# A change to a kernel

A Trainium2 kernel in raw Bass. Each change is traced through the code before it is run; then its result is given, and at the end why.

## The inputs

From the reference program:

~~~python
kernel_name = 'mk_conv_seq_d4_conv_nchw512_r4_7381de'
~~~

The reference program's inputs, by name, type and shape:

~~~text
x: float32 [16, 128, 16, 16]
L0_conv_w1: float32 [16, 256]
L0_conv_b1: float32 [16]
L0_conv_w2: float32 [128, 16]
L0_conv_b2: float32 [128]
L1_conv_reduce_w: float32 [64, 128]
L1_conv_reduce_b: float32 [64]
L1_conv_dw_w: float32 [64, 1, 3, 3]
L1_conv_dw_b: float32 [64]
L1_conv_bn_gamma: float32 [64]
L1_conv_bn_beta: float32 [64]
L1_conv_bn_mean: float32 [64]
L1_conv_bn_var: float32 [64]
L1_conv_gate_w1: float32 [8, 64]
L1_conv_gate_b1: float32 [8]
L1_conv_gate_w2: float32 [64, 8]
L1_conv_gate_b2: float32 [64]
L1_conv_temperature: float32 [8, 1, 1]
L1_conv_post_w: float32 [128, 128]
L1_conv_post_b: float32 [128]
L2_conv_gamma: float32 [128]
L2_conv_beta: float32 [128]
L2_conv_w_qkv: float32 [384, 128]
L2_conv_b_qkv: float32 [384]
L2_conv_w_proj: float32 [128, 128]
L2_conv_b_proj: float32 [128]
L3_conv_Wq: float32 [128, 128, 3, 3]
L3_conv_Wk: float32 [128, 128, 3, 3]
L3_conv_Wv: float32 [128, 128, 3, 3]
L3_conv_Wc: float32 [128, 128, 3, 3]
L3_conv_gamma: float32 [128]
L3_conv_beta: float32 [128]
~~~

## The kernel

This version passes the check below. Parts that the changes do not touch are left out, as marked.

~~~python
from contextlib import ExitStack
import numpy as np
import concourse.bass as bass
from concourse import mybir
N, C, H, W = 16, 128, 16, 16
HW = H * W
PAIRS = N // 2
PX = 2 * HW
P = 128
CH = HW // P
HID0 = 2 * C // 16
MID = C // 2
HID1 = MID // 8
HEADS = 8
DH = C // HEADS
SLOT = 32
QUADS = HEADS * SLOT // P
TAPS = 9
PW = W + 2
MIXES = 4
# ... lines 21 to 24 left out
HT = W // 2
GC = C // 32
GPX = P // N
BATCH = 4
BATCHES = HW // GPX // BATCH
L2_SCALE = DH ** -0.5
L3_SCALE = float(1.0 / np.sqrt(np.float32(C)))
FAR = -1e30
# ... lines 33 to 50 stand in the diff
    last = len(both) - 1
    copied = {done[2 * w]: w for w in range(3) if done[2 * w] is not None}
    summed = {min(done[2 * w] + 1, last): w for w in range(3) if done[2 * w] is not None}
    joined = {min(done[2 * w + 1] + 1, last): w for w in range(3) if done[2 * w + 1] is not None}
# ... lines 55 to 64 stand in the diff
F32R = mybir.dt.float32r
ALU = mybir.AluOpType
ACT = mybir.ActivationFunctionType
X = mybir.AxisListType.X
XY = mybir.AxisListType.XY
# ... lines 70 to 85 left out
def program(nc, x, small, convs, out):
    with ExitStack() as ctx:
# ... lines 88 to 111 left out
        o0 = sb("o0", [P, 2, HW])
        diff0 = sb("diff0", [P, 2, HW])
        sum_o0 = sb("sum_o0", [P, 2])
        sum_x = sb("sum_x", [P, 2])
        hid0 = sb("hid0", [HID0, 2])
        z0 = sb("z0", [P, 2])
        z0p = sb("z0p", [P, 2])
        se = sb("se", [P, 2])
        x1 = sb("x1", [P, 2, HW])
        red = sb("red", [P, H + 2, PW])
        xr = sb("xr", [P, HW])
# ... lines 123 to 126 left out
        rn = sb("rn", [P, 1])
# ... lines 128 to 130 left out
        ab = xh_ab[:, HW:2 * HW].rearrange("p (r f) -> p r f", r=2)
        x_t = sb("x_t", [P, 2, CH, C])
        xh_t = sb("xh_t", [P, CH, P])
        att0 = sb("att0", [P, 2, C])
        x_junk = sb("x_junk", [P, 2, HW])
        hid1 = sb("hid1", [2 * HID1, 1])
        z1 = sb("z1", [P, 1])
# ... lines 138 to 145 left out
        att1 = sb("att1", [P, P])
# ... lines 147 to 149 left out
        even = sb("even", [P, HW])
        dwa = even[:, :].rearrange("p (h w) -> p h w", w=W)
        filt = sb("filt", [P, HW])
        sq_junk = filt
        post_att = sb("post_att", [P, C])
        x2 = sb("x2", [P, 2, HW])
# ... lines 156 to 159 left out
        gvar = sb("gvar", [P, 2])
        grstd = sb("grstd", [P, 2])
# ... lines 162 to 164 left out
        xn = sb("xn", [P, 2, HW])
# ... lines 166 to 173 left out
        prob = sb("prob", [P, 2, 4, CH, HW])
# ... lines 175 to 181 left out
        windows = sb("windows", [P, 2, MIXES, H, HT])
        win_0 = sb("win_0", [P, 2, MIXES, 2, H + 2, HT], F32R)
        win_1 = sb("win_1", [P, 2, MIXES, 2, H + 2, HT], F32R)
        win_hi = [w[:, 0, :, :, :, :] for w in (win_0, win_1)]
        win_lo = [w[:, 1, :, :, :, :] for w in (win_0, win_1)]
        first = sb("first", [P, 2, HW])
# ... lines 188 to 217 left out
        bank = [ctx.enter_context(nc.psum_tensor(f"bank{n}", [P, 512], F32)) for n in range(8)]
        FRONT = (0, 1)
        S_BANK = 2
        ST_BANK = (3, 4)
        O_BANK = 5
        S2_BANK = 6
        CONV = 7
# ... lines 225 to 255 left out
        st_done, st_exp, pv_done, den_done, h_scaled = sem("st_done"), sem("st_exp"), sem("pv_done"), sem("den_done"), sem("h_scaled")
        o2_copied, ot_done, x2_res_done = sem("o2_copied"), sem("ot_done"), sem("x2_res_done")
        ht_done, ht_copied, proj_done, x3_done = sem("ht_done"), sem("ht_copied"), sem("proj_done"), sem("x3_done")
        x3_kept = sem("x3_kept")
        win_done, win_high, win_low = sem("win_done"), sem("win_high"), sem("win_low")
        group_done, first_copied, first_summed = sem("group_done"), sem("first_copied"), sem("first_summed")
        join_chain, joined = sem("join_chain"), sem("joined")
# ... lines 263 to 268 left out
        last_conv, last_chain, x3_back_in = sem("last_conv"), sem("last_chain"), sem("x3_back_in")
        y_done, y_stored = sem("y_done"), sem("y_stored")
        def tiled(t):
            return t[:, :].rearrange("p (t n x) -> p n t x", n=N, x=GPX)
# ... lines 273 to 279 stand in the diff
        def conv_steps(kind, j, cj, s):
            if cj is None:
                return []
            if isinstance(j, int) and j == PAIRS - 1:
                now = EVENTS_LAST[kind]
            else:
                now = EVENTS[kind]
            steps = [(cj - 1, EVENTS[kind][s + SLOTS])] if s + SLOTS in EVENTS[kind] and not (isinstance(cj, int) and cj == 0) else []
            return steps + ([(cj, now[s])] if s in now else [])
        def make_windows(dve, src, dst):
            even, odd = src[:, :, :, 0:W:2], src[:, :, :, 1:W:2]
            dve.tensor_scalar(dst[:, 0, :, :, 0:1], odd[:, :, :, 0:1], -1.0, None, ALU.mult)
            dve.tensor_tensor(dst[:, 0, :, :, 1:HT], odd[:, :, :, 0:HT - 1], odd[:, :, :, 1:HT], ALU.subtract)
            half = dve.tensor_tensor(dst[:, 1, :, :, :], even, odd, ALU.add)
            dve.tensor_tensor(dst[:, 2, :, :, :], odd, even, ALU.subtract)
            dve.tensor_copy(dst[:, 3, :, :, HT - 1:HT], even[:, :, :, HT - 1:HT])
            return half, dve.tensor_tensor(dst[:, 3, :, :, 0:HT - 1], even[:, :, :, 0:HT - 1], even[:, :, :, 1:HT],
                                           ALU.subtract)
        def halves(t):
            return t[:, :, :].rearrange("p m (e k) -> p m e k", e=2)
        def after(eng, s, value):
            if not (isinstance(value, int) and value <= 0):
                eng.wait_ge(s, value)
# ... lines 303 to 306 left out
        def _(sp):
# ... lines 308 to 320 left out
            def store_x3(j):
                sp.wait_ge(x3_done, 2 * j + 2)
# ... lines 323 to 343 left out
        def _(pool):
            pool.memset(pow_half[:, :], -0.5).then_inc(pool_set, 1)
            pool.memset(red[:, :, :], 0.0).then_inc(pool_set, 1)
# ... lines 347 to 352 left out
            def mix_weights(k):
# ... lines 354 to 358 left out
                pool.tensor_tensor(u2, u1, g[1], ALU.subtract).then_inc(w_mixed, 1)
# ... lines 360 to 369 left out
            def stage(what, i):
                if what == "diff0":
                    pool.wait_ge(o0_scaled, 2 * i + 2)
                    pool.wait_ge(x_loaded, 16 * i + 16)
                    pool.tensor_tensor(diff0[:, :, :], x_in[:, :, :], o0[:, :, :], ALU.subtract).then_inc(diff0_done, 1)
                if what == "rn":
                    pool.wait_ge(n2m_done, i + 1)
                    pool.tensor_tensor(rn[:, :], n2m[:, :], pow_half[:, 0:1], ALU.pow).then_inc(rn_done, 1)
                if what == "squares":
                    pool.wait_ge(ab_copied, i + 1)
                    pool.tensor_tensor(b_signed[:, :], ab[:, 1, :], c("sign_b").to_broadcast([P, P]),
                                       ALU.mult).then_inc(b_signed_done, 1)
                    pool.tensor_tensor(ab_sq[:, :, :], ab[:, :, :], ab[:, :, :], ALU.mult).then_inc(squares_done, 1)
                    pool.tensor_tensor(a_times_b[:, :], ab[:, 0, :], ab[:, 1, :], ALU.mult).then_inc(squares_done, 1)
                if what == "grstd":
                    pool.wait_ge(gvar_done, i + 1)
                    pool.tensor_tensor(grstd[:, :], gvar[:, :], pow_half[:, 0:2], ALU.pow).then_inc(grstd_done, 1)
            def residual(i):
                pool.wait_ge(x2_done, 2 * i + 2)
                after(pool, x3_done, 2 * i)
                pool.tensor_tensor(x2_res[:, :, :].rearrange("p m x -> p (m x)"),
# ... lines 391 to 399 stand in the diff
            def slots(j, late=None, early=None, cj=None):
# ... lines 401 to 407 stand in the diff
                        weights_low(2, w_hi[:, 2, :], w_lo[:, 2, :])
                    for k, w in conv_steps(1, j, cj, s):
                        first_sum(k, w)
                    for what, i in parts(POOL_SLOTS, s, early, late):
# ... lines 412 to 416 left out
            for s in range(SLOTS):
                for what, i in parts(POOL_SLOTS, s, 0, None):
                    stage(what, i)
            weights_low(0, w_hi[:, 0, :], w_lo[:, 0, :])
            for s in range(SLOTS):
                for what, i in parts(POOL_SLOTS, s, 1, 0):
# ... lines 423 to 427 left out
            pool.wait_ge(vec_set, 6)
            slots(0, 1, 2)
            slots(1, 2, 3, 0)
            with pool.Fori(4, PAIRS) as i:
                slots(i - 2, i - 1, i, i - 3)
            slots(PAIRS - 2, PAIRS - 1, None, PAIRS - 3)
            slots(PAIRS - 1, None, None, PAIRS - 2)
            first_sum(PAIRS - 2, 2)
            pool.wait_ge(pv_done, 2 * QUADS * PAIRS)
            mix_weights(3)
            weights_low(3, w3_hi, w3_lo)
            for w in range(2):
                first_sum(PAIRS - 1, w)
            for b in range(BATCHES):
# ... lines 442 to 448 left out
                if b == UNITS // UNITS_V[0]:
                    first_sum(PAIRS - 1, 2)
# ... lines 451 to 453 left out
            def low_half(i, s, h):
                pool.wait_ge(last_high, 4 * i + 2 * s + h + 1)
                for m in range(2):
                    ins = pool.tensor_tensor(win_lo[s][:, 2 * h:2 * h + 2, m, 1:H + 1, :],
# ... lines 458 to 468 left out
        def _(act):
            def split_weights(k, hi):
                act.wait_ge(w_mixed, 3 * k + 3)
                act.activation(w_mix, w_mix, ACT.Copy, scale=0.5).then_inc(w_halved, 1)
                act.activation(hi[:, 2 * KC:].rearrange("p (x c) -> p x c", x=2),
                               w_stage[:, :].rearrange("p (x c) -> p x c", x=3)[:, 0:3:2, :],
                               ACT.Copy).then_inc(w_split_hi, 1)
                act.wait_ge(w_halved, k + 1)
                act.activation(hi[:, 0:2 * KC], w_mix, ACT.Copy).then_inc(w_split_hi, 1)
            def values(i):
                act.wait_ge(v_done, i + 1)
                act.activation(v_t[:, :, :, :, :].rearrange("p m k h w -> p (m k h) w")[:, :, 0:DH],
                               bank[S_BANK][:, :].rearrange("p (n d) -> p n d", d=DH), ACT.Copy).then_inc(v_copied, 1)
            def ones_rows(i):
                for q in range(QUADS):
                    act.wait_ge(qk_low, 4 * i + QUADS + q + 1)
# ... lines 485 to 496 stand in the diff
            def stage(what, i):
                if what == "xt":
                    act.wait_ge(xt_done, i + 1)
                    act.activation(x_t[:, :, :, :].rearrange("p m k c -> p (m k c)"), bank[0][:, :],
                                   ACT.Copy).then_inc(xt_copied, 1)
                if what == "sum_x":
                    act.wait_ge(x_loaded, 16 * i + 16)
                    for m in range(2):
                        ins = act.activation(x_junk[:, m, :], x_in[:, m, :], ACT.Copy, accum_out=sum_x[:, m:m + 1])
                    ins.then_inc(sum_x_done, 1)
                if what == "att0":
                    act.wait_ge(e_min_done, i + 1)
                    for m in range(2):
                        act.activation(att0[:, m, :], bank[0][:, m * C:(m + 1) * C], ACT.Exp, bias=e_min[:, m:m + 1],
                                       scale=-1.0, accum_out=att0_sum[:, m:m + 1]).then_inc(att0_exp, 1)
                if what == "att0t":
                    act.wait_ge(att0t_done, i + 1)
                    act.activation(att0_t[:, :, :], bank[0][:, 2 * C:4 * C], ACT.Copy).then_inc(att0t_copied, 1)
                if what == "o0":
# ... lines 516 to 518 left out
                    for m in range(2):
                        act.activation(o0[:, m, :], bank[0][:, m * HW:(m + 1) * HW], ACT.Identity,
                                       scale=att0_inv[:, m:m + 1], accum_out=sum_o0[:, m:m + 1]).then_inc(o0_scaled, 1)
                if what == "hid0":
                    act.wait_ge(hid0_done, i + 1)
                    act.activation(hid0[:, :], bank[0][0:HID0, 0:2], ACT.Relu, bias=c("b1", HID0),
                                   scale=1.0 / HW).then_inc(hid0_relu, 1)
                if what == "z0":
                    act.wait_ge(z0_done, i + 1)
                    act.activation(z0[:, :], bank[0][:, 2:4], ACT.Exp, bias=neg_b2[:, :], scale=-1.0).then_inc(z0_exp, 1)
# ... lines 529 to 533 left out
                if what == "xr":
                    act.wait_ge(dw_tap, TAPS * i + TAPS)
                    act.activation(xr[:, :], even[:, :], ACT.Relu, bias=bn_shift[:, :],
                                   scale=bn_scale[:, :], accum_out=sum_xr[:, :]).then_inc(xr_done, 1)
                    act.wait_ge(xr_done, i + 1)
                    act.activation(sq_junk[:, :], xr[:, :], ACT.Square, accum_out=n2[:, :]).then_inc(n2_done, 1)
                if what == "hid1":
                    act.wait_ge(hid1_done, i + 1)
                    act.activation(hid1[:, :], bank[1][0:2 * HID1, HW:HW + 1], ACT.Relu, bias=c("gb1", 2 * HID1),
                                   scale=1.0 / HW).then_inc(hid1_relu, 1)
                if what == "z1":
                    act.wait_ge(z1_done, i + 1)
                    act.activation(z1[:, :], bank[1][:, HW + 1:HW + 2], ACT.Exp, bias=neg_gb2[:, :],
                                   scale=-1.0).then_inc(z1_exp, 1)
                if what == "ab":
                    act.wait_ge(dft_done, i + 1)
                    act.activation(ab[:, :, :], bank[1][:, HW:HW + 2 * P], ACT.Copy).then_inc(ab_copied, 1)
                if what == "even":
                    act.wait_ge(even_done, i + 1)
                    act.activation(even[:, :], bank[1][:, 0:HW], ACT.Copy).then_inc(even_copied, 1)
# ... lines 554 to 557 left out
                if what == "filt":
                    act.wait_ge(filt_done, i + 1)
                    act.wait_ge(z1_chain, 3 * i + 3)
                    act.activation(filt[:, :], bank[1][:, HW:2 * HW], ACT.Identity, scale=fscale[:, :]).then_inc(filt_scaled, 1)
            def o2_copy(j, g):
                act.wait_ge(pv_done, 2 * QUADS * j + g + 1)
                after(act, ot_done, 2 * j + g // QUADS)
                act.activation(o2[:, g % QUADS, :], bank[O_BANK][:, g % QUADS * HW:(g % QUADS + 1) * HW],
                               ACT.Copy).then_inc(o2_copied, 1)
            def h_copy(j, m):
                act.wait_ge(ht_done, 2 * j + m + 1)
                act.activation(h_c[:, m, :], bank[h_bank(m)][:, 0:HW], ACT.Copy).then_inc(ht_copied, 1)
            def qk_high_parts(i, what):
                for q in range(QUADS):
                    if what == "q":
                        act.wait_ge(qk_done, 4 * i + q + 1)
                        act.activation(q_hm[:, q, :], bank[FRONT[q]][:, :], ACT.Identity, bias=bq_lo[:, q:q + 1],
                                       scale=c("lo_rows")).then_inc(qk_high, 1)
                    else:
                        act.wait_ge(qk_done, 4 * i + QUADS + q + 1)
                        act.activation(k_hi[:, q, :], bank[ST_BANK[q]][:, :], ACT.Identity,
                                       bias=c("bk")[:, q:q + 1]).then_inc(qk_high, 1)
            def slots(j, late=None, early=None, cj=None):
                for s in range(SLOTS):
                    n = s - HEADS
                    before = not (isinstance(j, int) and j == 0)
                    if s == V_SLOT:
                        values(j)
                    if s == HEADS_SLOT and before:
                        h_copy(j - 1, 1)
                    if s == ONES_SLOT:
# ... lines 589 to 611 stand in the diff
                    qk_high_parts(late, "q")
# ... lines 613 to 620 stand in the diff
            act.wait_ge(vec_set, 5)
            act.wait_ge(pool_set, 7)
            for s in range(SLOTS):
                for what, i in parts(ACT_SLOTS, s, 0, None):
                    stage(what, i)
            split_weights(0, w_hi[:, 0, :])
            for s in range(SLOTS):
                for what, i in parts(ACT_SLOTS, s, 1, 0):
# ... lines 629 to 632 left out
            qk_high_parts(0, "k")
            slots(0, 1, 2)
            slots(1, 2, 3, 0)
            with act.Fori(4, PAIRS) as i:
                slots(i - 2, i - 1, i, i - 3)
# ... lines 638 to 644 stand in the diff
            first_copy(PAIRS - 1, 1)
            def v3t_copy(b):
                act.wait_ge(v3t_done, b + 1)
                if b >= 2:
                    act.wait_ge(virt_done, b - 1)
                act.activation(v3_t[:, b % 2, :, :], bank[2 + b % 2][:, :], ACT.Copy).then_inc(v3t_copied, 1)
            for b in range(BATCHES + 2):
                if b < BATCHES:
# ... lines 653 to 655 left out
                    for g in range(BATCH):
                        act.activation(att3[b % 2][:, g * P:(g + 1) * P], logit3[b % 2][:, g * P:(g + 1) * P], ACT.Exp,
# ... lines 658 to 661 left out
                if b == UNITS // UNITS_V[0]:
                    first_copy(PAIRS - 1, 2)
                a = b - 2
                if a >= 0:
                    act.wait_ge(att3t_done, a + 1)
                    act.activation(att3_t[:, batch(a)], bank[4 + a % 2][:, :], ACT.Copy).then_inc(att3t_copied, 1)
            for b in range(2, BATCHES + 1):
                if b < BATCHES:
                    v3t_copy(b)
                for a in (0, 1) if b == 2 else (b - 1,):
# ... lines 672 to 674 left out
                    act.activation(virt[:, batch(a)], bank[6 + a % 2][:, :], ACT.Copy).then_inc(virt_copied, 1)
                    act.activation(sq3[a % 2], bank[6 + a % 2][:, :], ACT.Square).then_inc(sq3_done, 1)
            def last_inputs(i, s):
# ... lines 678 to 680 left out
                for m in range(2):
                    n = 4 * i + 2 * s + m
                    act.activation(act3[s][:, m, :, :].rearrange("p h (t e) -> p h e t", e=2),
                                   tiled(virt)[:, bass.ds(n, 1), :, :].rearrange("p n (h e) t -> p (n h) e t", e=2),
                                   ACT.Relu, bias=lb[:, bass.ds(n, 1)], scale=la[:, bass.ds(n, 1)]).then_inc(act3_done, 1)
# ... lines 686 to 698 left out
        def _(dve):
# ... lines 700 to 705 left out
            dve.tensor_tensor(bn_shift[:, :], c("dw_b"), c("bn_mean"), ALU.subtract).then_inc(vec_pre, 1)
# ... lines 707 to 712 left out
            dve.tensor_tensor(proj_bias[:, :], bank[CONV][:, 0:1], c("bproj"), ALU.add).then_inc(vec_set, 1)
            dve.wait_ge(vec_set, 6)
            def stage(what, i):
# ... lines 716 to 722 left out
                if what == "se":
                    dve.wait_ge(z0_exp, i + 1)
                    dve.tensor_scalar(z0p[:, :], z0[:, :], 1.0, None, ALU.add).then_inc(z0_chain, 1)
                    dve.wait_ge(z0_chain, 2 * i + 1)
                    dve.reciprocal(se[:, :], z0p[:, :]).then_inc(z0_chain, 1)
# ... lines 728 to 749 left out
                if what == "xh":
                    dve.wait_ge(rn_done, i + 1)
                    dve.tensor_scalar(xh, xr[:, :], rn[:, :], None, ALU.mult).then_inc(xh_done, 1)
                    dve.wait_ge(n2m_done, i + 1)
                    dve.tensor_tensor(nrm[:, :], n2m[:, :], rn[:, :], ALU.mult).then_inc(xh_done, 1)
# ... lines 755 to 757 left out
                if what == "gate":
                    dve.wait_ge(z1_exp, i + 1)
                    dve.tensor_scalar(z1p[:, :], z1[:, :], 1.0, None, ALU.add).then_inc(z1_chain, 1)
# ... lines 761 to 772 left out
                if what == "att1_n":
# ... lines 774 to 776 left out
                    dve.tensor_scalar(att1_n[:, :], att1[:, :], att1_inv[:, :], None, ALU.mult).then_inc(att1_chain, 1)
# ... lines 778 to 781 left out
                if what == "x2":
# ... lines 783 to 788 left out
                    for m in range(2):
                        dve.wait_ge(x2_done, 2 * i + m + 1)
                        dve.bn_stats(stats[:, m, :], x2[:, m, :]).then_inc(gn_chain, 1)
# ... lines 792 to 797 left out
                if what == "gvar":
# ... lines 799 to 803 left out
                    dve.tensor_tensor(gm2[:, :], gmv[:, :, 1], gm2[:, :], ALU.subtract).then_inc(gn_chain, 1)
                    dve.wait_ge(gn_chain, 7 * i + 7)
                    dve.tensor_scalar(gvar[:, :], gm2[:, :], 1e-5, None, ALU.add).then_inc(gvar_done, 1)
                if what == "xn":
                    dve.wait_ge(grstd_done, i + 1)
                    dve.tensor_scalar(ga[:, :], grstd[:, :], c("gn_gamma"), None, ALU.mult).then_inc(xn_done, 1)
# ... lines 810 to 817 left out
            def qk_low_parts(i, what, quads=range(QUADS)):
                for q in quads:
                    if what == "q":
                        dve.wait_ge(qk_high, 4 * i + q + 1)
                        dve.scalar_tensor_tensor(q_hl[:, q, :], bank[FRONT[q]][:, :], c("bq")[:, q:q + 1],
                                                 q_hm[:, q, :].bitcast(F32), ALU.add, ALU.subtract).then_inc(qk_low, 1)
                    else:
                        dve.wait_ge(qk_high, 4 * i + QUADS + q + 1)
                        dve.scalar_tensor_tensor(k_lo[:, q, :], bank[ST_BANK[q]][:, :], c("bk")[:, q:q + 1],
                                                 k_hi[:, q, :].bitcast(F32), ALU.add, ALU.subtract).then_inc(qk_low, 1)
            def join_max(j, m):
                dve.wait_ge(maxt_done, 2 * j + m + 1)
                if m:
                    dve.wait_ge(st_done, 2 * HEADS * j + HEADS)
# ... lines 832 to 834 left out
            def row_max(j, n):
                m, h = n // HEADS, n % HEADS
                dve.wait_ge(s_done, 2 * HEADS * j + n + 1)
# ... lines 838 to 841 left out
            def normalise(j, m):
# ... lines 843 to 846 left out
                dve.tensor_tensor(h_t[:, :, :].rearrange("p k (h d) -> p (k h) d", d=DH), out_h[:, :, 0:DH],
                                  den2[:, :, :].rearrange("p k h -> p (k h)").unsqueeze(2)
                                  .to_broadcast([P, CH * HEADS, DH]), ALU.mult).then_inc(h_scaled, 1)
            def add_x2(j, m):
                dve.wait_ge(proj_done, 2 * j + m + 1)
                dve.wait_ge(x2_res_done, j + 1)
                after(dve, x3_kept, 16 * j)
                dve.tensor_tensor(x3_pair[:, m, :], bank[h_bank(m)][:, HW:2 * HW], x2_res[:, m, :],
                                  ALU.add).then_inc(x3_done, 1)
            def make_window(j, m):
                dve.wait_ge(x3_done, 2 * j + m + 1)
                after(dve, win_low, 2 * j)
# ... lines 859 to 867 stand in the diff
                dve.wait_ge(first_summed, 3 * j + w + 1)
                dve.wait_ge(group_done, GROUPS * j + 2 * w + 2)
                dve.tensor_tensor(first[:, 1, :], first[:, 1, :], second[:, 0:HW], ALU.subtract).then_inc(join_chain, 1)
                for e in range(2):
                    if e:
                        dve.wait_ge(join_chain, 3 * j + w + 1)
                    ins = dve.tensor_tensor(out[:, :, :, e, :], first[:, e, :].rearrange("p (n h t) -> p n h t", n=2, t=HT),
                                            second[:, e * HW:(e + 1) * HW].rearrange("p (n h t) -> p n h t", n=2, t=HT),
                                            (ALU.add, ALU.subtract)[e])
                ins.then_inc(joined, 1)
# ... lines 878 to 883 stand in the diff
                        row_max(j, s)
                    if s in K_LOW_SLOTS:
                        qk_low_parts(j, "k", (K_LOW_SLOTS.index(s),))
                    if s in WINDOW_SLOTS and before:
# ... lines 888 to 901 stand in the diff
                    qk_low_parts(late, "q")
                normalise(j, 1)
            dve.wait_ge(pool_set, 7)
            for s in range(SLOTS):
# ... lines 906 to 910 left out
            qk_low_parts(0, "q")
            slots(0, 1, 2)
            slots(1, 2, 3, 0)
            with dve.Fori(4, PAIRS) as i:
# ... lines 915 to 926 stand in the diff
            mask = c("mask3").unsqueeze(1).to_broadcast([P, BATCH, P])
            for b in range(BATCHES + 1):
                if b < BATCHES:
                    dve.wait_ge(dot3_done, b + 1)
# ... lines 931 to 943 left out
                if b == BATCHES - 1:
                    join(PAIRS - 1, 2)
# ... lines 946 to 957 left out
            dve.scalar_tensor_tensor(var3[:, :], tmv3[:, 1, :], 1e-5, tm3[:, :], ALU.add, ALU.subtract).then_inc(var3_done, 1)
# ... lines 959 to 978 left out
            def last_join(i, s):
# ... lines 980 to 985 left out
                dve.tensor_tensor(partial3[1], partial3[0], m2, ALU.subtract).then_inc(last_chain, 1)
# ... lines 987 to 990 left out
                dve.tensor_tensor(px[1], view(partial3[1]), view(m3), ALU.subtract).then_inc(last_chain, 1)
# ... lines 992 to 1011 left out
        def _(pe):
            mm, tr = pe.matmul, pe.transpose
            ident = c("ident")
            def product(w, slot, dst, g, k):
                hi, lo = (w_hi[:, w, :], w_lo[:, w, :]) if w < 3 else (w3_hi, w3_lo)
                mix, row = 2 * (g % 2) + k // KH, k % KH
                o = POS[mix] * KC + row * C
                hi, lo = hi[:, o:o + C], lo[:, o:o + C]
                x_hi, x_lo = [t[slot][:, mix, :, row:row + H, :] for t in (win_hi, win_lo)]
                dst = dst[:, k // KH * HW:(k // KH + 1) * HW]
                mm(dst, hi, x_hi, start=(row == 0), stop=False)
                mm(dst, hi, x_lo, start=False, stop=False)
                return mm(dst, lo, x_hi, start=False, stop=(row == KH - 1))
            def stage(what, i):
# ... lines 1026 to 1056 left out
                if what == "z0":
                    pe.wait_ge(hid0_relu, i + 1)
                    mm(bank[0][:, 2:4], c("w2", HID0), hid0[:, :], start=True, stop=True).then_inc(z0_done, 1)
# ... lines 1060 to 1071 left out
                if what == "z1":
                    pe.wait_ge(hid1_relu, i + 1)
                    mm(bank[1][:, HW + 1:HW + 2], c("gw2", 2 * HID1), hid1[:, :], start=True, stop=True).then_inc(z1_done, 1)
# ... lines 1075 to 1088 left out
                if what == "dot1":
# ... lines 1090 to 1092 left out
                    mm(bank[1][:, HW:HW + P], ab[:, 1, :], b_signed[:, :], start=False, stop=True).then_inc(dot1_done, 1)
                if what == "even":
                    pe.wait_ge(logit1_done, i + 1)
                    mm(bank[1][:, 0:HW], ab[:, 0, :], c("even_a"), start=True, stop=False)
                    mm(bank[1][:, 0:HW], ab[:, 1, :], c("even_b"), start=False, stop=True).then_inc(even_done, 1)
# ... lines 1098 to 1107 left out
                if what == "y1":
                    pe.wait_ge(patt_copied, i + 1)
                    pe.wait_ge(z0_exp, i + 1 if isinstance(i, int) and i == PAIRS - 1 else i + 2)
# ... lines 1111 to 1139 left out
            def scores(j, n):
# ... lines 1141 to 1143 left out
                if s_before(n):
                    pe.wait_ge(s_max, 2 * HEADS * j + s_before(n))
# ... lines 1146 to 1164 left out
            def scores_t_pair(j, n):
# ... lines 1166 to 1168 left out
                if n:
                    pe.wait_ge(st_exp, 2 * HEADS * j + n)
                else:
                    pe.wait_ge(k_rows, 2 * j + 2)
                for k in range(CH):
                    key = slice(m * HW + k * P, m * HW + (k + 1) * P)
                    for low in range(2):
                        for h in (n % HEADS, n % HEADS + 1):
# ... lines 1177 to 1182 left out
                            if low and k == CH - 1:
                                ins.then_inc(st_done, 1)
            def maxima_t(j, m):
                pe.wait_ge(s_max, 2 * HEADS * j + HEADS * (m + 1))
                if m:
                    pe.wait_ge(st_exp, 2 * HEADS * j + HEADS)
# ... lines 1189 to 1195 left out
            def values(j, g):
                m, quad = divmod(g, QUADS)
                pe.wait_ge(st_exp, 2 * HEADS * j + 4 * (g + 1))
                after(pe, o2_copied, 2 * QUADS * j + g - 1)
                if g == 0:
                    pe.wait_ge(v_copied, j + 1)
                    pe.wait_ge(s_max, 2 * HEADS * j + HEADS)
# ... lines 1203 to 1208 left out
            def result_t(j, m):
# ... lines 1210 to 1212 left out
                else:
                    pe.wait_ge(s_max, 2 * HEADS * (j + 1))
# ... lines 1215 to 1219 left out
            def heads_t(j, m):
                pe.wait_ge(h_scaled, 2 * j + m + 1)
                if m and not (isinstance(j, int) and j == PAIRS - 1):
# ... lines 1223 to 1227 left out
                pe.wait_ge(ht_copied, 2 * j + m + 1)
                mm(bank[h_bank(m)][:, HW:2 * HW], c("wproj"), h_c[:, m, :], start=True, stop=True).then_inc(proj_done, 1)
            def convolve(j, u0, u1):
                last_pair = isinstance(j, int) and j == PAIRS - 1
                for u in range(u0, u1):
# ... lines 1233 to 1247 stand in the diff
                before = not (isinstance(j, int) and j == 0)
                now = CONV_LAST if late is None else CONV_NOW
                units = sum(now)
                left = cj is not None and not (isinstance(cj, int) and cj == 0)
                for s in range(SLOTS):
                    n = s - HEADS
                    if n in (0, HEADS):
                        maxima_t(j, n // HEADS)
                    if n >= 0 and n % HEADS and n % 2 == 0:
                        scores_t_pair(j, n)
                    if n < HEADS and s % 2 == 0:
# ... lines 1259 to 1261 left out
                    if s == HEADS_SLOT and before:
                        heads_t(j - 1, 1)
                    if s == PROJECT_SLOT and before:
                        project_out(j - 1, 1)
                    if left:
                        u = sum(CONV_NOW) + sum(CONV_NEXT[:s])
                        convolve(cj - 1, u, u + CONV_NEXT[s])
                    if cj is not None:
                        convolve(cj, sum(now[:s]), sum(now[:s + 1]))
                    if n >= 4 and n % 4 == LAG - 1:
                        values(j, n // 4 - 1)
                    if s == OUT_SLOT:
                        result_t(j, 0)
                    if s == OUT_SLOT + 1:
                        heads_t(j, 0)
                    if s == OUT_SLOT + 2:
                        project_out(j, 0)
                    for what, i in parts(PE_SLOTS, s, early, late):
                        stage(what, i)
                    if n in (0, HEADS):
                        scores_t_pair(j, n)
                if late is not None:
                    project(late, "q", early=early)
                    values(j, 2 * QUADS - 1)
                    project(late, "k")
                    result_t(j, 1)
                else:
                    for k, step in enumerate((lambda: values(j, 2 * QUADS - 1), lambda: result_t(j, 1),
                                              lambda: heads_t(j, 1), lambda: project_out(j, 1))):
# ... lines 1291 to 1296 stand in the diff
                for what, i in parts(PE_SLOTS, s, 0, None):
                    stage(what, i)
            pe.wait_ge(vec_set, 6)
            for s in range(SLOTS):
                for what, i in parts(PE_SLOTS, s, 1, 0):
# ... lines 1302 to 1311 left out
            convolve(PAIRS - 1, 0, 4 * UNITS)
            pe.wait_ge(joined, 3 * PAIRS - 1)
            pe.wait_ge(x3_done, 2 * PAIRS)
# ... lines 1315 to 1317 left out
            def v3_transposed(b):
                if b == 0:
                    pe.wait_ge(joined, 3 * PAIRS)
# ... lines 1321 to 1334 left out
            units = 4 * UNITS
# ... lines 1336 to 1463 left out
~~~

## The check

Each version is built for the chip and then run in the instruction-level simulator with its race detector on. The run must end, and the outputs must be finite and agree with the reference within bounds. A version can fail by a data race, a semaphore race, a deadlock, NaN or inf, wrong values, a read of memory that it has not written, or a refusal by the build. The simulator fills memory that was never written with NaN and refuses most reads of bytes that still belong to an earlier tile.

## Change 1, to the kernel above

~~~diff
--- before.py
+++ after.py
@@ -33,18 +33,18 @@
 EARLY = ("xt", "sum_x", "energy", "e_min", "att0", "att0_inv", "att0t", "o0", "diff0", "hid0", "z0", "se", "x1", "red",
          "taps0", "taps1", "taps2")
 PE_SLOTS = {"xt": 2, "hid1": 3, "z1": 4, "energy": 4, "xht": 5, "dft": 7, "att0t": 7, "o0": 9, "dot1": 9, "even": 11,
-            "hid0": 12, "filt": 12, "z0": 13, "patt": 14, "y1": 15, "gsum": 17, "red": 19}
-ACT_SLOTS = {"xr": 0, "xt": 2, "sum_x": 3, "hid1": 3, "z1": 4, "att0": 6, "ab": 7, "att0t": 8, "o0": 10, "even": 11, "att1": 11,
-             "hid0": 12, "filt": 13, "z0": 14, "red": 19}
+            "hid0": 13, "filt": 12, "z0": 14, "patt": 14, "y1": 15, "gsum": 17, "red": 19}
+ACT_SLOTS = {"xr": 0, "xt": 2, "sum_x": 3, "hid1": 3, "z1": 4, "att0": 6, "ab": 7, "att0t": 8, "o0": 11, "even": 11, "att1": 11,
+             "hid0": 13, "filt": 13, "z0": 15, "red": 19}
 DVE_SLOTS = {"n2m": 1, "xh": 3, "xht": 5, "e_min": 5, "gate": 6, "att0_inv": 7, "logit1": 9, "att1_n": 12, "post_att": 14,
-             "se": 15, "x2": 16, "x1": 17, "gvar": 17, "xn": 19, "taps0": 20, "taps1": 21, "taps2": 22}
-POOL_SLOTS = {"rn": 1, "squares": 8, "diff0": 11, "grstd": 18}
+             "se": 16, "x2": 16, "x1": 17, "gvar": 17, "xn": 19, "taps0": 20, "taps1": 21, "taps2": 22}
+POOL_SLOTS = {"rn": 1, "squares": 8, "diff0": 12, "grstd": 18}
 SLOTS = 3 * HEADS
 UNITS = 6
 GROUPS = 6
-CONV_NOW = (0, 0, 0, 0, 0, 0, 0, 0, 0, 0, 0, 0, 0, 3, 1, 2, 0, 3, 1, 2, 0, 3, 0, 3)
-CONV_NEXT = (2, 1, 2, 1, 1, 2, 3, 2, 1, 3, 0, 0, 0, 0, 0, 0, 0, 0, 0, 0, 0, 0, 0, 0)
-CONV_LAST = (0, 0, 0, 0, 0, 0, 0, 0, 0, 0, 0, 0, 0, 3, 1, 2, 2, 3, 1, 3, 1, 2, 3, 3)
+CONV_NOW = (0, 0, 0, 0, 0, 0, 0, 0, 0, 0, 0, 0, 0, 2, 1, 3, 0, 3, 1, 2, 0, 3, 1, 2)
+CONV_NEXT = (3, 3, 0, 3, 0, 3, 1, 3, 2, 0, 0, 0, 0, 0, 0, 0, 0, 0, 0, 0, 0, 0, 0, 0)
+CONV_LAST = CONV_NOW
 def conv_events(now, rest):
     both = now + rest
     done = [next((s for s in range(len(both)) if sum(both[:s + 1]) >= UNITS * (g + 1)), None) for g in range(GROUPS)]
@@ -55,10 +55,10 @@
     return copied, summed, joined
 EVENTS, EVENTS_LAST = conv_events(CONV_NOW, CONV_NEXT), conv_events(CONV_LAST, ())
 K_LOW_SLOTS, V_SLOT, HEADS_SLOT, PROJECT_SLOT, ONES_SLOT = (3, 4), 3, 4, 5, 5
-WINDOW_SLOTS, ADD_SLOT, RESIDUAL_SLOT, HIGH_SLOT, LOW_SLOT = (5, 7), 6, 7, 10, 11
+WINDOW_SLOTS, ADD_SLOT, RESIDUAL_SLOT, HIGH_SLOTS, LOW_SLOTS = (8, 9), 6, 7, (10, 11), (11, 12)
 LN_GROUPS = (slice(0, 2), slice(2, N))
 UNITS_V = (2, 2, 2, 2, 2, 2)
-UNITS_END = (3, 3, 3, 3)
+UNITS_END = (2, 3, 3, 3, 7)
 LAG = 1
 OUT_SLOT = 2 * HEADS + 2
 F32 = mybir.dt.float32
@@ -273,7 +273,13 @@
         def batch(b):
             return slice(b * BATCH * P, (b + 1) * BATCH * P)
         def conv_bank(j, g):
-            return ST_BANK[0] if isinstance(j, int) and j == PAIRS - 1 and g % 2 else CONV
+            if isinstance(j, int) and j == PAIRS - 1 and g % 2:
+                return ST_BANK[0]
+            if isinstance(j, int) and j == PAIRS - 2 and g in (3, 5):
+                return S2_BANK
+            return CONV
+        def win_slot(j):
+            return 1 if isinstance(j, int) and j == PAIRS - 1 else 0
         def parts(table, s, early, late):
             return [(what, early if what in EARLY else late) for what, at in table.items()
                     if at == s and (early if what in EARLY else late) is not None]
@@ -391,9 +397,10 @@
                                    x2[:, :, :].rearrange("p m x -> p (m x)"),
                                    proj_bias[:, :].to_broadcast([P, PX]), ALU.add).then_inc(x2_res_done, 1)
             def window_low(j, m):
+                k = win_slot(j)
                 pool.wait_ge(win_high, 2 * j + m + 1)
-                pool.tensor_tensor(win_lo[0][:, :, m, 1:H + 1, :], windows[:, m, :, :, :],
-                                   win_hi[0][:, :, m, 1:H + 1, :].bitcast(F32), ALU.subtract).then_inc(win_low, 1)
+                pool.tensor_tensor(win_lo[k][:, :, m, 1:H + 1, :], windows[:, m, :, :, :],
+                                   win_hi[k][:, :, m, 1:H + 1, :].bitcast(F32), ALU.subtract).then_inc(win_low, 1)
             def first_sum(j, w):
                 pool.wait_ge(first_copied, 3 * j + w + 1)
                 pool.tensor_tensor(first[:, 0, :], first[:, 0, :], first[:, 1, :], ALU.add).then_inc(first_summed, 1)
@@ -401,7 +408,7 @@
                 for s in range(SLOTS):
                     if s == RESIDUAL_SLOT:
                         residual(j)
-                    if s == LOW_SLOT and not (isinstance(j, int) and j == 0):
+                    if s == LOW_SLOTS[1] and not (isinstance(j, int) and j == 0):
                         window_low(j - 1, 1)
                     if s == 0 and cj is None:
                         mix_weights(2)
@@ -485,12 +492,14 @@
                     act.activation(k_lo[:, q, :], k_lo[:, q, :].bitcast(F32), ACT.Identity, scale=c("hi_rows"),
                                    bias=c("one_row")).then_inc(k_rows, 1)
             def window_high(j, m):
-                after(act, group_done, GROUPS * j)
+                k = win_slot(j)
+                if k == 0:
+                    after(act, group_done, GROUPS * j)
                 act.wait_ge(win_done, 2 * j + m + 1)
-                act.activation(win_hi[0][:, :, m, 1:H + 1, :], windows[:, m, :, :, :], ACT.Copy).then_inc(win_high, 1)
+                act.activation(win_hi[k][:, :, m, 1:H + 1, :], windows[:, m, :, :, :], ACT.Copy).then_inc(win_high, 1)
             def first_copy(j, w):
                 act.wait_ge(group_done, GROUPS * j + 2 * w + 1)
-                if w:
+                if w or win_slot(j):
                     act.wait_ge(joined, 3 * j + w)
                 act.activation(first[:, :, :].rearrange("p a x -> p (a x)"), bank[conv_bank(j, 2 * w)][:, :],
                                ACT.Copy).then_inc(first_copied, 1)
@@ -589,23 +598,25 @@
                         ones_rows(j)
                     if s == 2 and cj is None:
                         split_weights(2, w_hi[:, 2, :])
-                    if n >= 0:
-                        act.wait_ge(st_done, 2 * HEADS * j + n + 1)
+                    if n >= 0 and n % 2 == 0:
                         if n % 4 == 0:
                             after(act, pv_done, 2 * QUADS * j + n // 4 - 1)
                         if n == 0 and cj is None:
                             act.wait_ge(w_split, 3)
-                        act.activation(prob[:, n // 4 % 2, n % 4, :, :], bank[ST_BANK[n % 2]][:, :], ACT.Exp,
-                                       scale=L2_SCALE).then_inc(st_exp, 1)
+                        for x in (n, n + 1):
+                            act.wait_ge(st_done, 2 * HEADS * j + x + 1)
+                            act.activation(prob[:, x // 4 % 2, x % 4, :, :], bank[ST_BANK[x % 2]][:, :], ACT.Exp,
+                                           scale=L2_SCALE).then_inc(st_exp, 1)
                     if n > 4 and n % 4 == LAG:
                         o2_copy(j, n // 4 - 1)
                     if s == OUT_SLOT + 1:
                         h_copy(j, 0)
+                    if s == OUT_SLOT + 4 and late is None:
+                        window_high(j, 0)
                     for k, w in conv_steps(0, j, cj, s):
                         first_copy(k, w)
-                    if s == HIGH_SLOT and before:
-                        window_high(j - 1, 0)
-                        window_high(j - 1, 1)
+                    if s in HIGH_SLOTS and before:
+                        window_high(j - 1, HIGH_SLOTS.index(s))
                     for what, i in parts(ACT_SLOTS, s, early, late):
                         stage(what, i)
                 if late is not None:
@@ -613,8 +624,6 @@
                 o2_copy(j, 2 * QUADS - 1)
                 if late is not None:
                     qk_high_parts(late, "k")
-                else:
-                    first_copy(cj, 2)
             act.wait_ge(pool_set, 1)
             act.activation(z1[:, :], pow_half[:, 0:1], ACT.Exp).then_inc(table_loaded, 1)
             act.wait_ge(cst_loaded, 16)
@@ -638,7 +647,7 @@
             slots(PAIRS - 2, PAIRS - 1, None, PAIRS - 3)
             slots(PAIRS - 1, None, None, PAIRS - 2)
             h_copy(PAIRS - 1, 1)
-            window_high(PAIRS - 1, 0)
+            first_copy(PAIRS - 2, 2)
             window_high(PAIRS - 1, 1)
             split_weights(3, w3_hi)
             first_copy(PAIRS - 1, 0)
@@ -859,9 +868,10 @@
                 make_windows(dve, x3_pair[:, m:m + 1, :].rearrange("p m (h w) -> p m h w", w=W),
                              windows[:, m, :, :, :].unsqueeze(2))[1].then_inc(win_done, 1)
             def window_low(j, m):
+                k = win_slot(j)
                 dve.wait_ge(win_high, 2 * j + m + 1)
-                dve.tensor_tensor(win_lo[0][:, :, m, 1:H + 1, :], windows[:, m, :, :, :],
-                                  win_hi[0][:, :, m, 1:H + 1, :].bitcast(F32), ALU.subtract).then_inc(win_low, 1)
+                dve.tensor_tensor(win_lo[k][:, :, m, 1:H + 1, :], windows[:, m, :, :, :],
+                                  win_hi[k][:, :, m, 1:H + 1, :].bitcast(F32), ALU.subtract).then_inc(win_low, 1)
             def join(j, w):
                 second = bank[conv_bank(j, 2 * w + 1)]
                 out = tiled(qkv3[w])[:, bass.ds(2 * j, 2), :, :].rearrange("p n (h e) t -> p n h e t", e=2)
@@ -878,6 +888,8 @@
             def slots(j, late=None, early=None, cj=None):
                 before = not (isinstance(j, int) and j == 0)
                 for s in range(SLOTS):
+                    for k, w in conv_steps(2, j, cj, s):
+                        join(k, w)
                     if s in (HEADS, 2 * HEADS):
                         join_max(j, s // HEADS - 1)
                     if s < 2 * HEADS:
@@ -888,14 +900,15 @@
                         make_window(j - 1, WINDOW_SLOTS.index(s))
                     if s == ADD_SLOT and before:
                         add_x2(j - 1, 1)
-                    for k, w in conv_steps(2, j, cj, s):
-                        join(k, w)
-                    if s == LOW_SLOT and before:
+                    if s == LOW_SLOTS[0] and before:
                         window_low(j - 1, 0)
                     if s == OUT_SLOT:
                         normalise(j, 0)
                     if s == OUT_SLOT + 2:
                         add_x2(j, 0)
+                    if s == OUT_SLOT + 3 and late is None:
+                        make_window(j, 0)
+                        window_low(j, 0)
                     for what, i in parts(DVE_SLOTS, s, early, late):
                         stage(what, i)
                 if late is not None:
@@ -915,12 +928,11 @@
                 slots(i - 2, i - 1, i, i - 3)
             slots(PAIRS - 2, PAIRS - 1, None, PAIRS - 3)
             slots(PAIRS - 1, None, None, PAIRS - 2)
-            make_window(PAIRS - 1, 0)
+            join(PAIRS - 2, 1)
             add_x2(PAIRS - 1, 1)
-            window_low(PAIRS - 1, 0)
             make_window(PAIRS - 1, 1)
+            window_low(PAIRS - 1, 1)
             join(PAIRS - 2, 2)
-            window_low(PAIRS - 1, 1)
             join(PAIRS - 1, 0)
             join(PAIRS - 1, 1)
             dve.wait_ge(w_split, 4)
@@ -1233,15 +1245,21 @@
                     g, k = divmod(u, UNITS)
                     if u == 0:
                         pe.wait_ge(win_low, 2 * j + 2)
-                        after(pe, joined, 3 * j)
+                        if not last_pair:
+                            after(pe, joined, 3 * j)
                     if k == 0 and g and not last_pair:
-                        if g % 2:
+                        if conv_bank(j, g) == S2_BANK:
+                            pe.wait_ge(x3_done, 2 * PAIRS - 1)
+                            after(pe, joined, 3 * j + 2 if g == 5 else 0)
+                        elif conv_bank(j, g - 1) == S2_BANK:
+                            pe.wait_ge(first_copied, 3 * j + 2)
+                        elif g % 2:
                             pe.wait_ge(first_copied, 3 * j + g // 2 + 1)
                         else:
                             pe.wait_ge(joined, 3 * j + g // 2)
                     if k == 0 and g >= 2 and last_pair:
                         pe.wait_ge(joined if g % 2 else first_copied, 3 * j + g // 2)
-                    ins = product(g // 2, 0, bank[conv_bank(j, g)][:, :], g, k)
+                    ins = product(g // 2, win_slot(j), bank[conv_bank(j, g)][:, :], g, k)
                     if k == UNITS - 1:
                         ins.then_inc(group_done, 1)
             def slots(j, late=None, early=None, cj=None):
@@ -1291,6 +1309,7 @@
                         convolve(cj, units, units + UNITS_END[k])
                         units += UNITS_END[k]
                         step()
+                    convolve(cj, units, units + UNITS_END[4])
             pe.wait_ge(cst_loaded, 16)
             mm(bank[CONV][:, 0:1], c("wproj"), c("bv"), start=True, stop=True).then_inc(bias_mm, 1)
             for s in range(SLOTS):
~~~

### Trace

1. Hunks in order.
- Tables: `hid0`, `z0`, `o0`, `se`, `diff0` move a slot later. `CONV_NOW`, `CONV_NEXT` and `CONV_LAST` change.
- Slot constants: window work moves to 8/9, 10/11 and 11/12. `UNITS_END` becomes (2,3,3,3,7).
- `conv_bank`: pair 6, groups 3 and 5, go to `S2_BANK`. `win_slot`: pair 7 uses `win_1`.
- Pool `window_low` is indexed by `k`, at slot 12.
- ACT: `window_high` skips `group_done` when `k` is 1. `first_copy(7,0)` waits on `joined`. Exps run in pairs. `window_high(7,0)` moves to slot 22 and `first_copy(6,2)` after `h_copy(7,1)`.
- DVE: joins move to the start of a slot. `make_window(7,0)` and `window_low(7,0)` move to slot 21; the tail is reordered.
- PE: new waits for S2, the `joined` wait is dropped for pair 7, and a final `convolve` of 7 is added.

2. Unit counts. `CONV_NOW` is 2+1+3+3+1+2+3+1+2 = 18. `CONV_NEXT` is 3+3+3+3+1+3+2 = 18. `UNITS_END` is 18. Each pair gets 36 = 6·6 units. Groups finish at slots 15, 19, 23, 25, 29, 32. So copies fall at {15, 23, 29}, sums at {16, 24, 30}, joins at {20, 26, 33}. `EVENTS_LAST` gives copies {15, 23}, sums {16, 23}, join {20}. For pair 6 this leaves copy 2, sum 2 and joins 1 and 2. The tails issue `first_copy(PAIRS - 2, 2)`, `first_sum(PAIRS - 2, 2)`, `join(PAIRS - 2, 1)` and `join(PAIRS - 2, 2)`, so each step occurs exactly once.

3. Steady state (j=3, cj=2, left-over pair 1): does a join at the start of a slot block PE? Join (1,1) opens DVE slot 2. It needs `group_done` 10, finished in PE slot 1, and sum 1 from Pool slot 0. Group 4 starts at PE slot 3 and waits `joined` 5, which that join supplies. Group 5 starts in slot 6 and needs `first_copied` 6, from ACT slot 5. Join (1,2) opens slot 9, after PE slot 8 ends group 5. The chain only looks backwards in slots.

4. Windows in the same trip. `make_window(2,·)` runs at slots 8 and 9, after `add_x2` at 6. `window_high` at 10 waits `group_done` 12, reached at PE slot 8, so `win_0` is no longer being read. The low halves run at 11 (DVE) and 12 (Pool). PE slot 13 waits `win_low` 6 and `joined` 6. `windows` is overwritten only after `win_low` reaches 2j, which counts both low halves, so both incrementing engines must have finished.

5. Stage shifts. ACT `o0` at 11 precedes Pool `diff0` at 12, whose wait is `o0_scaled, 2 * i + 2`. PE `hid0` at 13 is followed by the ACT relu at 13, PE `z0` at 14 (waits `hid0_relu`), ACT `z0` at 15 and DVE `se` at 16. PE `y1` at slot 15 waits `z0_exp` from ACT slot 15. Could ACT be stuck there? Before that stage it runs `first_copy(cj,0)`, which needs group 0. PE issues those units in slot 15 ahead of its stages, so `y1` gets its value. The bank writes of `patt` and the waits of `hid0` are in left-out lines.

6. Paired exps. `scores_t_pair(j,n)` produces both heads of an even n and waits `st_exp` n. ACT at n=2 waits `st_done` 3 and 4, both from PE's pair at slot 10. Heads n and n+1 share n//4, so the `pv_done` wait at n%4==0 still protects the `prob` half. `values` at n=4 needs exps 0..3, issued by slot 10.

7. Slots(7), DVE slots 20 and 21. Join (6,0) needs `group_done` 38, done at PE slot 19. Then `add_x2(7,0)` brings `x3_done` to 15. `make_window(7,0)` waits `win_low` 14, already met. `window_low(7,0)` then waits `win_high` 15 from ACT slot 22. Does ACT need later DVE work first? Its exps 14 and 15 need PE slot 22. PE slot 21 starts group 2, waiting `joined` 19, already supplied by join (6,0). No cycle forms.

8. PE tail. u=18 (group 3, S2) waits `x3_done` 15. u=24 (group 4, CONV) waits `first_copied` 20, the copy of group 2 at ACT slot 23. u=30 (group 5, S2) waits `joined` 20, the join that reads group 3. Join (6,1) needs `group_done` 40, reached at u=23 ahead of `heads_t(7,1)`. DVE reaches it after `normalise(7,1)`, which needs `result_t(7,1)`, issued earlier still. `project_out(7,1)` needs `h_copy(7,1)`, which ACT issues before `first_copy(6,2)`. That copy needs group 4 (u=29), after `project_out`. All waits resolve.

9. Is S2 otherwise busy while group 3 accumulates? Score readers finish by DVE slot 15, before `x3_done` 15. The definition of `h_bank` and the bank of `result_t` are left out. The wait on 2·PAIRS−1 fits the m=0 head bank being S2. The printed lines do not show `heads_t(7,1)` writing S2.

10. Pair 7 dropped its `joined` 21 wait. Does group 0 overwrite CONV too early? The last pair-6 data in CONV is group 4, read by `first_copy(6,2)`. ACT issues that before `window_high(7,1)`, and the Trainium skill states that ScalarE's queue is strict FIFO. `win_high` 16 feeds DVE `window_low(7,1)`, hence `win_low` 16, which PE awaits at u=0. Group 5 of pair 6 lies in S2, so join (6,2) may run alongside. `first` is protected by `if w or win_slot(j)`, waiting `joined` 21. Pair 7 group 1 uses bank 3, whose exps and heads precede `win_low` 16. Groups 2 to 5 wait 22/22/23/23, alternately `first_copied` and `joined`.

11. `win_1`: is it free and padded? Its rows 1..16 are written by `window_high`/`window_low` for both m before `win_low` 16. Rows 0 and 17 and any view placed over it are in left-out lines. The last phase already uses `win_lo[s]` with rows 1:H+1 only, so padding is needed there as well. The wait on `w_split, 3` before the first `prob` write suggests that weight staging shares `prob` rather than `win_1`. Last-phase writers follow data that needs all 24 joins, hence all reads of pair 7.

12. DVE tail: `join(6,1)`, `add_x2(7,1)`, `make_window`, `window_low(7,1)`, `join(6,2)`. `window_low(7,1)` waits on ACT past `first_copy(6,2)`, which needs `joined` 20 and group 4 only. No cycle.

13. Weighing. No fault is found in printed lines. The riskiest new access is pair 7's group 0 on CONV without a `joined` wait, closed by `pe.wait_ge(win_low, 2 * j + 2)` through ACT order. Left-out aliases of `win_1` and S2 remain a residual risk. The forecast is a pass.

Verdict before the run: it passes the check (chance of passing: 79 in 100).

### Result

The version passed the check. It also gave the right result on a Trainium2 chip.

## Why change 1 passed

A near version failed with a data race:

~~~text
RaceCondition: Single-core race (core 0)
READ(first) without proper synchronization with prior op WRITE(first) which is Pool instruction #114, but this READ is only synchronized with Pool instructions through #113.
Prior Instruction I-316 :  PL TensorTensor wait:S[first_copied]>=20 out=[dt.float32@first_set:[[512, 128], [1, 256]]] in=[dt.float32@first_set:[[512, 128], [1, 256]], dt.float32@first_set+256:[[512, 128], [1, 256]]] op=AluOpType.add  update:S[first_summed]++1
[cut]
~~~

From that version to this one:

~~~diff
--- before.py
+++ after.py
@@ -440,5 +440,4 @@
             slots(PAIRS - 2, PAIRS - 1, None, PAIRS - 3)
             slots(PAIRS - 1, None, None, PAIRS - 2)
-            first_sum(PAIRS - 2, 1)
             first_sum(PAIRS - 2, 2)
             pool.wait_ge(pv_done, 2 * QUADS * PAIRS)
~~~

The risky place is the hand-over of pair 6's groups from the slot schedule to the tails. `CONV_LAST = CONV_NOW` finishes group 2 in slot 23, the last slot. `min(done[2 * w] + 1, last)` clamps its sum to slot 23, so `first_sum(6, 1)` runs inside `slots`, and the Pool tail rightly holds only `first_sum(PAIRS - 2, 2)`. Joins 1 and 2 fall to the DVE tail.

The near version added `first_sum(PAIRS - 2, 1)` to the Pool tail. Its wait, `first_copied` at 20, is 3·6+1+1 and is the one printed on I-316, so that sum ran twice. The first run takes `first_summed` to 20, which satisfies the join's `dve.wait_ge(first_summed, 3 * j + w + 1)`. The duplicate writes `first` again with nothing ordering it against that join. The message says the READ is synchronised only through #113, while #114 wrote. It does not name the reader; likely it is the duplicate itself, which reads `first[:, 0, :]` right behind the first run's write, with a wait on `first_copied` alone. The duplicate would also add `first[:, 1, :]` twice and raise `first_summed` to 21 early (not run as a separate case).

The deciding rule comes from the code: one sum and one increment per group pair. The message shows the breach.

The trace in hindsight. The forecast was right. Step 2 decided it: it lists pair 6's sums at {16, 23}, leaves only "copy 2, sum 2 and joins 1 and 2" to the tails, and concludes "each step occurs exactly once", the property the near version broke. Step 13 named pair 7's group 0 on CONV as the riskiest access. That order does hold, but the near failure lay in the `first` hand-over. Steps 5, 9 and 11 leaned on left-out lines: `patt` and `hid0` details, `h_bank` and `result_t`, the padding and aliases of `win_1`. The `prob` staging remark in step 11 is a guess. The passing run shows no fault from the S2 and `win_1` doubts; the chip result agrees for these inputs.

To carry over. When a change moves work between a generated slot schedule and hand-written tails, compute the event tables, including the clamp at the last slot, and count that each copy, sum and join is issued exactly once for the boundary pair.
